# A change to a kernel

A Trainium2 kernel in Tile. Each change is traced through the code before it is run; then its result is given, and at the end why.

## The inputs

From the reference program:

~~~python
kernel_name = 'mk_conv_attn_hybrid_d4_conv_nchw96_8ba86c'
~~~

The reference program's inputs, by name, type and shape:

~~~text
x: float32 [4, 96, 64, 64]
L0_conv_ln_g: float32 [2, 96]
L0_conv_ln_b: float32 [2, 96]
L0_conv_in_w: float32 [2, 96, 384]
L0_conv_conv_w: float32 [2, 192, 4]
L0_conv_conv_b: float32 [2, 192]
L0_conv_xproj_w: float32 [2, 192, 38]
L0_conv_dt_w: float32 [2, 6, 192]
L0_conv_dt_b: float32 [2, 192]
L0_conv_A_log: float32 [2, 192, 16]
L0_conv_Dp: float32 [2, 192]
L0_conv_out_w: float32 [2, 192, 96]
L0_conv_gp_w: float32 [96, 96]
L0_conv_gp_b: float32 [96]
L0_conv_fus_w: float32 [96, 192]
L0_conv_fus_b: float32 [96]
L0_conv_bn_g: float32 [96]
L0_conv_bn_b: float32 [96]
L1_conv_conv_w: float32 [96, 1, 7, 7]
L1_conv_conv_b: float32 [96]
L1_conv_ln_g: float32 [96]
L1_conv_ln_b: float32 [96]
L1_conv_w1: float32 [96, 384]
L1_conv_b1: float32 [384]
L1_conv_w2: float32 [384, 96]
L1_conv_b2: float32 [96]
L1_conv_layer_scale: float32 [96, 1, 1]
L2_attn_Wqkv: float32 [96, 288]
L2_attn_bqkv: float32 [288]
L2_attn_Wff: float32 [96, 96]
L2_attn_bff: float32 [96]
L2_ffn_W1: float32 [384, 96]
L2_ffn_b1: float32 [384]
L2_ffn_W2: float32 [96, 384]
L2_ffn_b2: float32 [96]
L3_attn_w1: float32 [192, 96]
L3_attn_bn1_gamma: float32 [192]
L3_attn_bn1_beta: float32 [192]
L3_attn_bn1_mean: float32 [192]
L3_attn_bn1_var: float32 [192]
L3_attn_r: float32 [192, 192]
L3_attn_i: float32 [192, 192]
L3_attn_rb: float32 [192]
L3_attn_ib: float32 [192]
L3_attn_w2: float32 [96, 192]
L3_attn_bn2_gamma: float32 [96]
L3_attn_bn2_beta: float32 [96]
L3_attn_bn2_mean: float32 [96]
L3_attn_bn2_var: float32 [96]
L3_ffn_W1: float32 [384, 96]
L3_ffn_b1: float32 [384]
L3_ffn_W2: float32 [96, 384]
L3_ffn_b2: float32 [96]
~~~

## The kernel

This version passes the check below. Parts that the changes do not touch are left out, as marked.

~~~python
from contextlib import ExitStack
import numpy as np
import concourse.bass as bass
import concourse.tile as tile
from concourse import mybir
from concourse.masks import make_identity
F32 = mybir.dt.float32
F16 = mybir.dt.float16
F8 = mybir.dt.float8e5
BF16 = mybir.dt.bfloat16
AF = mybir.ActivationFunctionType
ALU = mybir.AluOpType
PSUM = bass.MemoryType.PSUM
DRAM = bass.MemoryType.DRAM
B, C, HW, L = 4, 96, 64, 4096
NT = B * L
T = 1024
NSC = L // T
MB = 512
EPS = 1e-5
DIN, NST, DTR = 192, 16, 6
HID = 384
N1, N2, NF = 128, 32, 192
ACT_EXP_LN = "natural_log_exp_and_others"
# ... lines 25 to 41 left out
class Net:
    def __init__(self, tc, ins, out):
        self.tc, self.nc, self.ins, self.out = tc, tc.nc, ins, out
    def v(self, name, j=0, w=1):
        a = V96[name][0] + j
        return self.vec[:, a : a + w]
    def v128(self, name, j=0, w=1):
        a = V128[name][0] + j
        return self.vec128[:, a : a + w]
    def rsqrt(self, pool, src, name):
        nc = self.nc
        p, n = src.shape
        r = pool.tile([p, n], F32, name=name, tag=name)
        nc.scalar.activation(r, src, AF.Sqrt, bias=self.eps[:p])
        nc.vector.reciprocal(r, r)
        return r
    def consts(self, ctx):
        tc, nc, ins = self.tc, self.nc, self.ins
        pool = ctx.enter_context(tc.tile_pool(name="const", bufs=1))
        self.cpool = pool
        self.vec = pool.tile([C, NV96], F32, name="vec")
        nc.sync.dma_start(self.vec, ins["vec96"])
        self.vec128 = pool.tile([128, NV128], F32, name="vec128")
        nc.sync.dma_start(self.vec128, ins["vec128"])
        self.ones = pool.tile([C, C], F32, name="ones")
        nc.vector.memset(self.ones, 1.0)
        self.eps = pool.tile([128, 1], F32, name="eps")
        nc.vector.memset(self.eps, EPS)
        self.ident = pool.tile([128, 128], F32, name="ident")
        make_identity(nc, self.ident)
        self.center = pool.tile([C, C], F32, name="center")
        nc.vector.tensor_scalar_add(self.center, self.ident[:C, :C], -1.0 / C)
        self.stats = pool.tile([C, NT // MB, 6], F32, name="stats")
        self.osc = pool.tile([C, 1], F32, name="osc")
        self.osh = pool.tile([C, 1], F32, name="osh")
    def layer0(self, dram, scratch):
        tc, nc, ins = self.tc, self.nc, self.ins
        x_in = ins["x"]
        with ExitStack() as ctx:
            cp = ctx.enter_context(tc.tile_pool(name="l0c", bufs=1))
            psum = ctx.enter_context(tc.tile_pool(name="l0p", bufs=2, space=PSUM))
            psum_x = ctx.enter_context(tc.tile_pool(name="l0x", bufs=2, space=PSUM))
            psum_y = ctx.enter_context(tc.tile_pool(name="l0y", bufs=2, space=PSUM))
            exp_ln = lambda: tc.keep_in_program_order(nc.scalar.preload_act_table_set(ACT_EXP_LN))
            exp_ln()
            def load(pool, name, shape, dtype=F32):
                t = pool.tile(shape, dtype, name=name)
                nc.sync.dma_start(t, ins[name])
                return t
            def small(rows, cols):
                return psum.tile([128, MB], F32, name="w_ps", tag="ps")[:rows, :cols]
            w_x = cp.tile([C + 1, 2, 4, DIN], F32, name="w_x")
            w_z = cp.tile([C + 1, 2, DIN], F32, name="w_z")
            sel_b = cp.tile([C, 4, 128], BF16, name="sel_bq")
            part = cp.tile([C, 2, C], BF16, name="partq")
            fo = cp.tile([128, 3, C], F32, name="fo")
            dp = cp.tile([128, 2, 3, 128], F32, name="dp")
            sel_r = load(cp, "sel_r", [128, 32])
            xproj = load(cp, "xproj", [128, 3, 2, 3 * 2 * NST + DTR])
            dtw = cp.tile([97 + DTR, 2, DIN], F32, name="dtw")
# ... lines 102 to 106 left out
            nega = cp.tile([128, 48], F32, name="nega")
            fbias = cp.tile([C, B], F32, name="fbias")
            pooled = cp.tile([C, B * NSC], F32, name="pooled")
            with tc.tile_pool(name="l0s", bufs=1) as wk:
# ... lines 111 to 114 left out
                one = wk.tile([1, C + 1], F32, name="one")
                nc.vector.memset(one, 1.0)
                rows = wk.tile([C + 1, 2 * 4 * DIN], F32, name="conv_taps")
# ... lines 118 to 122 left out
                bias = wk.tile([C + 1, 2, DIN], F32, name="conv_bias")
                nc.sync.dma_start(bias[C:], ins["conv_bias"])
                aug = wk.tile([C, C + 1], F32, name="aug")
                for i in range(2):
# ... lines 127 to 132 left out
                    nc.vector.tensor_add(w_x[C:, i, 3], w_x[C:, i, 3], bias[C:, i])
                    nc.vector.tensor_copy(w_z[:, i], ps[:, DIN:])
                    for p in range(3):
                        nc.vector.tensor_scalar_mul(dp[:, i, p], self.ident, self.v128("Dp", 3 * i + p))
# ... lines 137 to 143 left out
            wk = ctx.enter_context(tc.tile_pool(name="l0w", bufs=1))
            halo = cp.tile([C + 1, B, 2, 3], F32, name="halo")
            state = cp.tile([128, B, 2, 24], F32, name="state")
            n = cp.tile([C + 1, T + 3], F32, name="n")
            nc.vector.memset(n[C:], 1.0)
            dbl = cp.tile([97 + DTR, T], F32, name="dbl")
            nc.vector.memset(dbl[C:], 1.0)
            r3s = [cp.tile([C, T], BF16, name=f"r3{k}") for k in range(2)]
            for r3 in r3s:
                nc.vector.memset(r3, 0.0)
            xd = dram.tile([C, B, T], F32, name="xd")
            halves = [slice(a, a + MB) for a in range(0, T, MB)]
            AHEAD = 3
            def tile_ps(rows=C):
                return psum.tile([128, MB], F32, name="ps", tag="ps")[:rows]
            def mm(ps, w, rhs, start=True, stop=True, shift=0, **kw):
                for at in halves:
                    at_in = slice(at.start + shift, at.stop + shift)
                    nc.tensor.matmul(ps[:, at], w, rhs[:, at_in], start=start, stop=stop, **kw)
            both = [(at, slice(64 * q, 64 * q + 64)) for q, at in enumerate(halves)]
            def spread(ws, rhs, p):
                ps = tile_ps(128)
                for k, (w, shift) in enumerate(ws):
                    for at, rows in both:
                        nc.tensor.matmul(
                            ps[rows],
                            w[:, 64 * p : 64 * p + 64],
                            rhs[:, at.start + shift : at.stop + shift],
                            start=k == 0,
                            stop=k == len(ws) - 1,
                            skip_group_check=True,
                        )
                return ps
            def join(pss, w, x, start=True):
                for p in range(3):
                    for ps, (at, rows) in zip(pss, both):
                        nc.tensor.matmul(ps, w[rows, p], x[rows, p], start=start and p == 0, stop=p == 2)
            def exp_set():
                nc.scalar.preload_act_table_set(ACT_EXP_LN)
            def global_pool():
                for b in range(B):
                    for s in range(NSC):
                        xt = wk.tile([128, T + 1], F32, name="gp_x", tag="hs", bufs=9)[:C, :T]
                        nc.sync.dma_start(xt, x_in[b, :, s * T : (s + 1) * T])
                        k = b * NSC + s
                        nc.vector.reduce_sum(pooled[:, k : k + 1], xt, axis=mybir.AxisListType.X)
                    yield
                pool4 = cp.tile([C, B], F32, name="pool4")
                nc.vector.reduce_sum(pool4, pooled.rearrange("p (b s) -> p b s", b=B), axis=mybir.AxisListType.X)
                ps = small(C, B)
                nc.tensor.matmul(ps, gpw, pool4, start=True, stop=True)
                gp = cp.tile([C, B], F32, name="gp")
                nc.scalar.activation(gp, ps, AF.Relu, scale=1.0 / L, bias=self.v("gp_b"))
                yield
                ps = small(C, B)
                nc.tensor.matmul(ps, fus[:, 1, :], gp, start=True, stop=True)
                nc.scalar.activation(fbias, ps, AF.Identity, bias=self.v("fus_b"))
                yield
            def load_x(b, s, i):
                x = wk.tile([C, T], F32, name="x", tag="x", bufs=2)
                nc.sync.dma_start(x, xd[:, b] if i else x_in[b, :, s * T : (s + 1) * T])
                return x
            def first_stage(k):
                b, s, i = items[k]
                m = made[k]
                steps = {}
                def at_slot(t):
                    def keep(f):
                        steps.setdefault(t - 24, []).append(f)
                    return keep
                @at_slot(-10)
                def _():
                    m["xn"] = load_x(b, s, i)
                    if s == 0:
                        nc.gpsimd.memset(n[:, :3], 0.0)
                    else:
                        nc.gpsimd.tensor_copy(n[:, :3], halo[:, b, i])
                @at_slot(-6)
                def _():
                    m["ps"] = [tile_ps(), tile_ps()]
                    for at, ps in zip(halves, m["ps"]):
                        nc.tensor.matmul(ps, self.center, m["xn"][:, at], start=True, stop=True)
                @at_slot(-5)
                def _():
                    m["sq"] = wk.tile([C, T], F32, name="sq", tag="sq")
                    for at, ps in zip(halves, m["ps"]):
                        nc.scalar.activation(m["sq"][:, at], ps, AF.Square)
                        nc.scalar.copy(n[:C, 3 + at.start : 3 + at.stop], ps)
                @at_slot(-4)
                def _():
                    m["ps"] = [tile_ps(), tile_ps()]
                    for at, ps in zip(halves, m["ps"]):
                        nc.tensor.matmul(ps, self.ones, m["sq"][:, at], start=True, stop=True)
                @at_slot(-3)
                def _():
                    for ps in m["ps"]:
                        nc.scalar.activation(ps, ps, AF.Ln, scale=1.0 / C, bias=self.eps[:C])
                        nc.scalar.activation(ps, ps, AF.Exp, scale=-0.5)
                @at_slot(-2)
                def _():
                    for at, ps in zip(halves, m["ps"]):
                        x = n[:C, 3 + at.start : 3 + at.stop]
                        nc.vector.tensor_mul(x, x, ps)
                    if s < NSC - 1:
                        nc.gpsimd.tensor_copy(halo[:, b, i], n[:, T:])
                def parts_of(name, ws, rhs, slots, bufs):
                    def into(p, ps):
                        if p == 0:
                            m[name] = wk.tile([128, 3, MB], F32, name=name, tag=name, bufs=bufs)
                        nc.scalar.copy(m[name][:, p], ps)
                    for p, (t, out) in enumerate(slots):
                        at_slot(t)(lambda p=p: m.update({(name, p): spread(ws, rhs, p)}))
                        at_slot(out)(lambda p=p: into(p, m[name, p]))
                parts_of("xc", [(w_x[:, i, k], k) for k in range(4)], n, ((-1, 0), (0, 1), (2, 3)), 2)
                @at_slot(3)
                def _():
                    nc.scalar.activation(m["xc"], m["xc"], AF.Silu)
                    exp_set()
                nb = 6 * NST + DTR
                r3 = m["r3"] = r3s[k % 2]
                @at_slot(5)
                def _():
                    m["ps"] = [tile_ps(128), tile_ps(128)]
                    join([ps[:nb] for ps in m["ps"]], xproj[:, :, i], m["xc"])
                @at_slot(6)
                def _():
                    for at, ps in zip(halves, m["ps"]):
                        nc.scalar.copy(r3[:32, at], ps[:32])
                        nc.scalar.copy(dbl[:nb, at], ps[:nb])
                    cd = m["cd"] = dram.tile([2 * NST, T], F32, name="cd", tag="cd", bufs=2)
                    nc.sync.dma_start(cd, dbl[: 2 * NST])
                def less(r):
                    for at, ps in zip(halves, m["ps"]):
                        nc.tensor.matmul(ps[:C], part[:, r], r3[:, at], start=False, stop=True, skip_group_check=True)
                def next_part(r):
                    rows = slice(32 * r + 32, 32 * r + 64)
                    for at, ps in zip(halves, m["ps"]):
                        nc.scalar.copy(r3[rows, at], ps[rows])
                for r in range(2):
                    at_slot(7 + 2 * r)(lambda r=r: less(r))
                    at_slot(8 + 2 * r)(lambda r=r: next_part(r))
                parts_of("delta", [(dtw[:, i], 0)], dbl, ((10, 11), (10, 11), (11, 12)), 1)
                @at_slot(12)
                def _():
                    nc.scalar.activation(m["delta"], m["delta"], AF.Softplus)
                    exp_set()
                parts_of("z", [(w_z[:, i], 3)], n, ((16, 17), (16, 17), (17, 18)), 2)
                @at_slot(13)
                def _():
                    m["dd"] = dram.tile([DIN, T], F32, name="dd", tag="dd", bufs=2)
                    for at, rows in both:
                        nc.sync.dma_start(m["dd"].rearrange("(p c) t -> c p t", p=3)[:, :, at], m["delta"][rows])
                def du(p, n):
                    if p == 0:
                        m["ud"] = dram.tile([DIN, T], F32, name="ud", tag="ud", bufs=2)
                    of = slice(p, p + n)
                    u = wk.tile([128, 2, MB], F32, name="du", tag="du")[:, :n]
                    nc.gpsimd.tensor_mul(u, m["delta"][:, of], m["xc"][:, of])
                    to = m["ud"].rearrange("(p c) t -> c p t", p=3)[:, of]
                    for at, rows in both:
                        nc.sync.dma_start(to[:, :, at], u[rows])
                at_slot(14)(lambda: du(0, 1))
                at_slot(20)(lambda: du(1, 2))
                @at_slot(19)
                def _():
                    nc.scalar.activation(m["z"], m["z"], AF.Silu)
                    exp_set()
                for p in range(3):
                    for j in range(2):
                        at_slot((16, 24, 32)[p] + j)(lambda p=p, j=j: load_d(m, "dd", p, j))
                        at_slot((18, 26, 34)[p] + j)(lambda p=p, j=j: load_d(m, "ud", p, j))
                for g, t in ((0, 10), (1, 21), (3, 23), (2, 25)):
                    at_slot(t)(lambda g=g: load_c(m, g))
                at_slot(12)(lambda: load_b(m, 3))
                at_slot(15)(lambda: load_b(m, 2))
                return steps
            def load_s(made, name, row, bufs):
                t = wk.tile([128, T], F32, name=name, tag=name, bufs=bufs)
                for s4 in range(4):
                    nc.sync.dma_start(
                        t[32 * s4 : 32 * s4 + 32], made["cd"][row + s4 : row + s4 + 1].to_broadcast([32, T])
                    )
                return t
            def load_c(made, g):
                made["crep", g] = load_s(made, "crep", NST + 4 * g, 5)
            def load_b(made, g):
                made["brep", g] = load_s(made, f"brep{g}", 4 * g, g - 1)
            def load_d(made, k, p, j):
                t = wk.tile([128, T], F32, name=f"{k}b", tag=f"{k}b", bufs=4)
                row = 64 * p + 32 * j
                for s4 in range(4):
                    nc.sync.dma_start(t[32 * s4 : 32 * s4 + 32], made[k][row : row + 32])
                made[k, p, j] = t
            items = [(b, s, i) for s in range(NSC) for i in range(2) for b in range(B)]
            made = [{} for _ in items]
            eight = [(0, 0), (0, 1), (3, 0), (1, 1), (1, 0), (3, 1), (2, 0), (2, 1)]
            order = [(p, g, j) for p in range(3) for g, j in eight]
            pool_tiles = (2, 5, 7, 10, 13, 15, 18, 21)
            group_starts = (0, 3, 6, 8, 11, 14, 16, 19, 22)
            NTL = len(order)
            last = len(items) * NTL
            def on_pool(m):
                return m % NTL in pool_tiles
            def column(t):
                h, g, j = order[t]
                return (h * 2 + j) * 4 + g
            def rep(m):
                k, t = divmod(m, NTL)
                x = psum_x.tile([128, T], F32, name="rep", tag="xu")
                mm(x, sel_b[:, order[t][1], :], made[k]["r3"])
                u = psum_x.tile([128, T], F32, name="u", tag="xu")
                return x, u
            def exp(m):
                k, t = divmod(m, NTL)
                h, g, j = order[t]
                col = items[k][2] * 24 + column(t)
                if on_pool(m):
                    da = psum_x.tile([128, T], F32, name="dap", tag="xu")
                else:
                    da = wk.tile([128, T], F32, name="da", tag="da", bufs=AHEAD + 1)
                made[k]["da", t] = da
                nc.scalar.activation(da, made[k]["dd", h, j], AF.Exp, scale=nega[:, col : col + 1])
            def times_b(m):
                k, t = divmod(m, NTL)
                h, g, j = order[t]
                u = made[k]["u", t] = wk.tile([128, T], F32, name="up", tag="up", bufs=2)
                nc.gpsimd.tensor_mul(u, made[k]["ud", h, j], made[k]["brep", g])
            def scan(m, x, u):
                k, t = divmod(m, NTL)
                b, s, i = items[k]
                h, g, j = order[t]
                if on_pool(m):
                    u = made[k].pop(("u", t))
                else:
                    nc.vector.tensor_mul(u, made[k]["ud", h, j], x)
                hs = made[k]["hs", t] = wk.tile([128, T + 1], F32, name="hs", tag="hs", bufs=9)
                col = column(t)
                st = state[:, b, i, col : col + 1]
                nc.vector.tensor_tensor_scan(hs[:, 1:], made[k].pop(("da", t)), u, 0.0 if s == 0 else st, ALU.mult, ALU.add)
            def times_c(m):
                k, t = divmod(m, NTL)
                hs = made[k]["hs", t]
                nc.gpsimd.tensor_mul(hs[:, :T], hs[:, 1:], made[k]["crep", order[t][1]])
            def keep_state(m):
                k, t = divmod(m, NTL)
                b, s, i = items[k]
                col = column(t)
                if s < NSC - 1:
                    nc.scalar.copy(state[:, b, i, col : col + 1], made[k]["hs", t][:, T:])
            def start_y(k, p):
                y = made[k]["y", p] = psum_y.tile([128, MB], F32, name="y", tag="y")
                nc.tensor.matmul(y, dp[:, items[k][2], p], made[k]["xc"][:, p], start=True, stop=True)
            def sum_y(k, t0):
                for q, at in enumerate(halves):
                    for t in (t0, t0 + 1):
                        p, g, j = order[t]
# ... lines 400 to 408 left out
            def gate(k, p):
                z = made[k]["z"][:, p]
                nc.vector.tensor_mul(z, made[k]["y", p], z)
            def project(k):
                b, s, i = items[k]
                pss = made[k]["out"] = [tile_ps(), tile_ps()]
                for at, ps in zip(halves, pss):
                    w = fus[:, 0] if i else self.ident[:C, :C]
                    nc.tensor.matmul(ps, w, made[k]["x"][:, at], start=True, stop=False)
                join(pss, fo if i else out_w, made[k]["z"], start=False)
            def finish(k):
                b, s, i = items[k]
                o = wk.tile([C, T], F32, name="o", tag="sq")
                a = b * L + s * T
                for at, ps in zip(halves, made[k]["out"]):
                    if i == 0:
                        nc.scalar.copy(o[:, at], ps)
                    else:
                        nc.scalar.activation(o[:, at], ps, AF.Identity, bias=fbias[:, b : b + 1])
                        nc.vector.bn_stats(self.stats[:, (a + at.start) // MB, :], o[:, at])
                nc.sync.dma_start(scratch[:, a : a + T] if i else xd[:, b], o)
                made[k].clear()
            b_slots = {2: 5, 4: 7, 7: 10, 9: 13, 12: 15, 15: 18, 18: 21, 23: NTL + 2}
            engines = {mybir.EngineType.PE, mybir.EngineType.DVE, mybir.EngineType.Activation, mybir.EngineType.Pool}
            with tc.manual_schedule(engines=engines):
                gp = global_pool()
                stages = [first_stage(k) for k in range(len(items))]
                first = min(stages[0])
                for m in range(first, last + 17):
                    k, t = divmod(m, NTL)
                    if 0 <= m < last:
                        scan(m, *xu)
                    if 0 <= m + 1 < last:
                        if on_pool(m + 1):
                            exp(m + 1)
                        elif (t + 1) % NTL in group_starts:
                            xu = rep(m + 1)
                    if 0 <= m + AHEAD < last and not on_pool(m + AHEAD):
                        exp(m + AHEAD)
                    if 1 <= m <= last:
                        times_c(m - 1)
                    if 3 <= m < last + 3:
                        keep_state(m - 3)
                    if -1 <= m and t in b_slots and m - t + b_slots[t] < last:
                        times_b(m - t + b_slots[t])
                    for k0 in range(max(k - 1, 0), min(k + 1, len(items))):
                        at = m - NTL * k0
                        for p in range(3):
                            if at == 8 * p + 3:
                                start_y(k0, p)
                            if at - 8 * p in (4, 6, 8, 10):
                                sum_y(k0, at - 4)
                            if at == 8 * p + 11:
                                gate(k0, p)
                        if at == 34:
                            made[k0]["x"] = load_x(*items[k0])
                        if at == 39:
                            project(k0)
                        if at == 40:
                            finish(k0)
                    for k0 in range(max(k - 1, 0), min(k + 3, len(items))):
                        for f in stages[k0].get(m - NTL * k0, ()):
                            f()
                    if m in (-20, -17, -14, -11, 13, 14):
                        next(gp)
            mv = cp.tile([C, 2], F32, name="mv")
            nc.vector.bn_aggr(mv, self.stats)
            r = self.rsqrt(cp, mv[:, 1:2], "bn_r")
            nc.vector.tensor_mul(self.osc, r, self.v("bn_g"))
            nc.vector.tensor_mul(r, mv[:, 0:1], self.osc)
            nc.vector.tensor_sub(self.osh, self.v("bn_b"), r)
    def consts2(self, wk, small):
        tc, nc, ins = self.tc, self.nc, self.ins
        pool = self.pool2
        def load(name, shape, dtype=F32):
            t = pool.tile(shape, dtype, name=name)
            nc.sync.dma_start(t, ins[name])
            return t
        self.c_w1 = load("c_w1", [C, HID])
        self.c_w2 = load("c_w2", [128, 3, C])
        self.c_b1 = pool.tile([128, 3], F32, name="c_b1s")
        ps = small(128, 4)
# ... lines 491 to 496 left out
        ls = wk.tile([128, C], F32, name="ls_row")
# ... lines 498 to 500 left out
        self.c_b2 = pool.tile([C, 1], F32, name="c_b2s")
# ... lines 502 to 507 left out
        for k in ("f2", "f3"):
            a = wk.tile([C, HID], F32, name="w1raw", tag="raww1")
            nc.sync.dma_start(a, ins[f"{k}_w1"])
            w1 = pool.tile([C, HID], F8, name=f"{k}w1q")
            nc.vector.tensor_copy(w1, a, saturate=False)
            a = wk.tile([128, 3, C], F32, name="w2raw", tag="raww2")
            nc.sync.dma_start(a, ins[f"{k}_w2"])
            w2 = pool.tile([128, 3, C], F8, name=f"{k}w2q")
            nc.vector.tensor_copy(w2, a, saturate=False)
            b1 = pool.tile([128, 3], F32, name=f"{k}b1q")
            b2 = pool.tile([C, 1], F32, name=f"{k}b2q")
            for b, src in ((b1, self.v128(f"{k}_b1", 0, 3)), (b2, self.v(f"{k}_b2"))):
                q = wk.tile(list(b.shape), F8, name="bq", tag=f"bq{b.shape[0]}{k}")
# ... lines 521 to 524 left out
        rows = wk.tile([C + 1, 4, NF], F32, name="bn1_rows")
        nc.sync.dma_start(rows, ins["bn1_rows"].partition_broadcast(C + 1))
        s1 = wk.tile([C + 1, NF], F32, name="bn1_s")
# ... lines 528 to 531 left out
        shift = wk.tile([C + 1, NF], F32, name="bn1_b")
# ... lines 533 to 535 left out
        self.s2 = pool.tile([C, 1], F32, name="bn2_s")
        nc.vector.tensor_mul(self.s2, r, self.v("g2"))
        self.b2 = pool.tile([C, 1], F32, name="bn2_b")
        nc.vector.tensor_mul(self.b2, self.s2, self.v("m2"))
        nc.vector.tensor_sub(self.b2, self.v("be2"), self.b2)
        raw = wk.tile([C, NF], F32, name="a_w2raw")
        nc.sync.dma_start(raw, ins["a_w2"])
        gain = wk.tile([C, C], F32, name="bn2_d")
        nc.vector.tensor_scalar_mul(gain, self.ident[:C, :C], self.s2)
        self.a_w2 = pool.tile([C, 2, C], F32, name="a_w2s")
# ... lines 546 to 553 left out
    def layer1(self, scratch, t):
        tc, nc, ins = self.tc, self.nc, self.ins
        NR = L // 128
        GC = 4
        engines = {mybir.EngineType.PE, mybir.EngineType.DVE, mybir.EngineType.Activation, mybir.EngineType.Pool}
        with ExitStack() as ctx:
            xpool = ctx.enter_context(tc.tile_pool(name="l1x", bufs=1))
            xt = xpool.tile([128, C, B, NR + 4], F32, name="xt")
            cb = xpool.tile([C, 1], F32, name="cb")
            with (
                tc.manual_schedule(engines=engines),
                tc.tile_pool(name="l1a", bufs=1) as wk,
                tc.tile_pool(name="l1ap", bufs=1, space=PSUM) as psum,
            ):
                for at in (slice(0, 2), slice(NR + 2, NR + 4)):
                    nc.gpsimd.memset(xt[:, :, :, at], 0.0)
                def tokens(b, s):
                    at = slice(b * L + s * T, b * L + (s + 1) * T)
                    o = wk.tile([C, T], F32, name="o", tag="o", bufs=3)
                    nc.sync.dma_start(o, scratch[:, at])
                    xr = wk.tile([C, T], F32, name="xr", tag="xr", bufs=3)
                    nc.sync.dma_start(xr, ins["x"][b, :, s * T : (s + 1) * T])
                    nc.scalar.activation(o, o, AF.Identity, scale=self.osc, bias=self.osh)
                    nc.vector.tensor_add(t[:, at], o, xr)
                def turn(b, s):
                    for h in range(2):
                        ps = psum.tile([128, 4, C], F32, name="xt_ps", tag="xt", bufs=4)
                        for d in range(4):
                            a = b * L + s * T + (4 * h + d) * 128
                            nc.tensor.matmul(ps[:, d], t[:, a : a + 128], self.ident[:C, :C], start=True, stop=True)
                        r = 2 + s * (T // 128) + 4 * h
                        dst = xt[:, :, b, r : r + 4].rearrange("p c r -> p r c")
                        if h:
                            nc.vector.tensor_copy(dst, ps)
                        else:
                            nc.scalar.copy(dst, ps)
# ... lines 590 to 595 left out
                ps = psum.tile([128, 4, C], F32, name="cb_ps", tag="xt", bufs=4)[:C, 0, :1]
                nc.tensor.matmul(ps, self.center, self.v("c_b"), start=True, stop=True)
                nc.vector.tensor_copy(cb, ps)
                def load(g):
                    w = wk.tile([128, GC, 4, 128], F32, name="band", tag="band", bufs=3)
                    nc.sync.dma_start(w, ins["band"][g])
                    return w
                def outer(g):
                    x2 = wk.tile([128, 2 * GC, B, NR], F32, name="x2", tag="x2", bufs=3)
                    at = slice(g * 2 * GC, (g + 1) * 2 * GC)
                    nc.gpsimd.tensor_copy(x2[:64], xt[:64, at, :, 4:])
                    nc.gpsimd.tensor_copy(x2[64:], xt[64:, at, :, :NR])
                    return x2
                def small(rows, cols):
                    ps = psum.tile([128, 4, C], F32, name="w_ps", tag="xt", bufs=4)
                    return ps.rearrange("p a c -> p (a c)")[:rows, :cols]
                x2 = [outer(0)]
                for g in range(C // GC):
# ... lines 614 to 618 left out
                    ps = psum.tile([128, GC, B, NR], F32, name="cv_ps", tag="cv", bufs=4)
# ... lines 620 to 631 left out
            wk = ctx.enter_context(tc.tile_pool(name="l1w", bufs=1))
            psum = ctx.enter_context(tc.tile_pool(name="l1p", bufs=1, space=PSUM))
            acc, sq, xc, g = {}, {}, {}, {}
            def back(i):
                ps = psum.tile([C, 4, 128], F32, name="tp_ps", tag="tp")
                b, r = divmod(4 * i, NR)
                for d in range(4):
                    nc.tensor.matmul(ps[:, d], xt[:, :, b, 2 + r + d], self.ident, start=True, stop=True)
                acc[i] = wk.tile([C, MB], F32, name="acc", tag="acc", bufs=5)
                nc.vector.tensor_copy(acc[i], ps.rearrange("p r n -> p (r n)"))
            def centered(i):
                ps = psum.tile([C, MB], F32, name="xc_ps", tag="ln", bufs=2)
                nc.tensor.matmul(ps, self.center, acc.pop(i), start=True, stop=True)
                sq[i] = wk.tile([C, MB], F32, name="sq", tag="sq", bufs=6)
                nc.scalar.activation(sq[i], ps, AF.Square, bias=cb)
                xc[i] = wk.tile([C, MB], F32, name="xc", tag="xc", bufs=9)
                nc.vector.tensor_scalar_add(xc[i], ps, cb)
            def normed(i):
                ps = psum.tile([C, MB], F32, name="v_ps", tag="ln", bufs=2)
                nc.tensor.matmul(ps, self.ones, sq.pop(i), start=True, stop=True)
                rs = wk.tile([C, MB], F32, name="rs", tag="rs", bufs=3)
                nc.scalar.activation(rs, ps, AF.Ln, scale=1.0 / C, bias=self.eps[:C])
                nc.scalar.activation(rs, rs, AF.Exp, scale=-0.5)
                nc.gpsimd.tensor_mul(xc[i], xc[i], rs)
            def hidden(i):
                g[i] = wk.tile([128, 3, MB], F32, name="g", tag="g", bufs=3)
                n = xc.pop(i)
                for m in range(3):
                    ps = psum.tile([128, MB], F32, name="g_ps", tag="g", bufs=4)
                    nc.tensor.matmul(ps, self.c_w1[:, m * 128 : (m + 1) * 128], n, start=True, stop=True)
                    nc.scalar.activation(g[i][:, m, :], ps, AF.Gelu, bias=self.c_b1[:, m : m + 1])
            def out(i):
                ps = psum.tile([C, MB], F32, name="m_ps", tag="m")
                for m in range(3):
                    nc.tensor.matmul(ps, self.c_w2[:, m, :], g[i][:, m, :], start=m == 0, stop=m == 2)
                g.pop(i)
                td = t[:, i * MB : (i + 1) * MB]
                nc.vector.scalar_tensor_tensor(td, ps, self.c_b2, td, ALU.add, ALU.add)
# ... lines 670 to 690 left out
    def norm_steps(self, t, wk, psum):
        nc = self.nc
        xc, sq, rs = {}, {}, {}
        def center(i):
            a = i * MB % NT
            xc[i] = psum.tile([C, MB], F32, name="xc_ps", tag="xc", bufs=3)
            nc.tensor.matmul(xc[i], self.center, t[:, a : a + MB], start=True, stop=True)
            sq[i] = wk.tile([C, MB], F32, name="sq", tag="sq", bufs=3)
            nc.scalar.activation(sq[i], xc[i], AF.Square)
        def scale(i):
            ps = psum.tile([C, MB], F32, name="v_ps", tag="v")
            nc.tensor.matmul(ps, self.ones, sq.pop(i), start=True, stop=True)
            r = rs[i] = wk.tile([C, MB], F32, name="rs", tag="rs", bufs=3)
            nc.scalar.activation(r, ps, AF.Ln, scale=1.0 / C, bias=self.eps[:C])
            nc.scalar.activation(r, r, AF.Exp, scale=-0.5)
        def norm(i, out, **kw):
            nc.vector.tensor_mul(out, xc.pop(i), rs.pop(i), **kw)
        return center, scale, norm
    def layer2(self, t, h3):
        tc, nc = self.tc, self.nc
        NB = L // MB
        n = B * NB
        engines = {mybir.EngineType.PE, mybir.EngineType.DVE, mybir.EngineType.Activation, mybir.EngineType.Pool}
        with ExitStack() as ctx:
            wk = ctx.enter_context(tc.tile_pool(name="l2w", bufs=1))
            psum = ctx.enter_context(tc.tile_pool(name="l2p", bufs=1, space=PSUM))
# ... lines 717 to 722 left out
            for k in range(2):
                h = wk.tile([C + 1, L], F32, name=f"h{k}")
# ... lines 725 to 727 left out
            def block(i):
                b, s = divmod(i, NB)
                return hs[b % 2][:, s * MB : (s + 1) * MB]
            def turn(i):
                h = block(i)
                ps = psum.tile([128, 4, C + 1], F32, name="ht_ps", tag="ht")
                for d in range(4):
                    nc.tensor.matmul(
                        ps[:, d], h[:, d * 128 : (d + 1) * 128], self.ident[: C + 1, : C + 1], start=True, stop=True
                    )
                ht[i] = wk.tile([128, 4, C + 1], F32, name="ht", tag="hts", bufs=2)
                nc.scalar.copy(ht[i], ps)
            def products(i):
                b, s = divmod(i, NB)
                if s == 0:
                    gram[b] = psum.tile([C + 1, C + 1], F32, name="gram", tag="gram")
                h = ht.pop(i)
                for d in range(4):
                    nc.tensor.matmul(
                        gram[b], h[:, d], h[:, d], start=s == 0 and d == 0, stop=s == NB - 1 and d == 3
                    )
            def small(w, x, rows, name):
                ps = psum.tile([C + 1, C], F32, name="small_ps", tag="small")[:rows]
                nc.tensor.matmul(ps, w, x, start=True, stop=True)
                r = wk.tile([C + 1, C], F32, name=name, tag=name, bufs=2)[:rows]
                return r, ps
            def weights(b):
                m = {}
                def one():
                    m["g"] = wk.tile([C + 1, C + 1], F32, name="grams", tag="grams")
                    nc.scalar.copy(m["g"], gram.pop(b))
                def two():
                    m["p"], ps = small(m["g"], self.wkv[:, :C], C + 1, "gk")
                    nc.scalar.copy(m["p"], ps)
                def three():
                    m["m"], ps = small(self.wkv[:, C:], m["p"], C, "kv")
                    nc.vector.tensor_mul(m["m"], ps, self.mask)
                def four():
                    m["w"], ps = small(m["m"], self.wff, C, "mw")
                    nc.scalar.copy(m["w"], ps)
                def five():
                    g[b], ps = small(self.wqt, m["w"], C + 1, "g")
                    nc.scalar.copy(g[b], ps)
                return [one, two, three, four, five]
            def out(i):
                ps = psum.tile([C, MB], F32, name="o_ps", tag="o")
                nc.tensor.matmul(ps, g[i // NB], block(i), start=True, stop=True)
                td = t[:, i * MB : (i + 1) * MB]
                nc.vector.scalar_tensor_tensor(td, ps, self.v("bff"), td, ALU.add, ALU.add)
# ... lines 777 to 809 left out
    def ffn_steps(self, k, t, wk, psum, tags, out=None):
# ... lines 811 to 813 left out
        def xq(i):
            x[i] = wk.tile([C, MB], F8, name="xq", tag="xq", bufs=2)
            return x[i]
        def hidden(i):
            xi = x.pop(i)
            q = hq[i] = wk.tile([128, 3, MB], F8, name="hq", tag="hq", bufs=3)
            for m in range(3):
                ps = psum.tile([128, MB], F32, name="h_ps", tag=tags[m])
                nc.tensor.matmul(ps, w1[:, m * 128 : (m + 1) * 128], xi, start=True, stop=True)
                y = wk.tile([128, MB], F16, name="y", tag="y", bufs=4)
                nc.scalar.copy(y, ps)
                y2 = wk.tile([128, MB], F16, name="y2", tag="y2", bufs=4)
                nc.vector.tensor_scalar(y2, y, b1[:, m : m + 1], 0.0, ALU.add, ALU.max)
                nc.gpsimd.tensor_copy(q[:, m, :], y2, saturate=False)
        def project(i):
            ps = psum.tile([C, MB], F32, name="y_ps", tag=tags[3])
            q = hq.pop(i)
            for m in range(3):
                nc.tensor.matmul(ps, w2[:, m, :], q[:, m], start=m == 0, stop=m == 2)
            z = wk.tile([C, MB], F16, name="z", tag="z", bufs=2)
            nc.vector.tensor_copy(z, ps)
            z2 = wk.tile([C, MB], F16, name="z2", tag="z2", bufs=2)
            nc.vector.tensor_scalar_add(z2, z, b2)
            td = t[:, i * MB : (i + 1) * MB]
            nc.gpsimd.tensor_add(td, td, z2)
            if out is not None:
                b, s = divmod(i, L // MB)
                nc.sync.dma_start(out[b, :, s * MB : (s + 1) * MB], td)
        return hidden, project, xq
    def qffn(self, t, k, out):
# ... lines 844 to 846 left out
        with ExitStack() as ctx:
            wk = ctx.enter_context(tc.tile_pool(name=f"{k}w", bufs=2))
            psum = ctx.enter_context(tc.tile_pool(name=f"{k}p", bufs=1, space=PSUM))
# ... lines 850 to 864 left out
    def fourier(self, dram, t, h):
        tc, nc, ins = self.tc, self.nc, self.ins
        CG, G, K1 = 24, 6, 65
        PER = CG // G
        units = [(b, half) for b in range(B) for half in range(2)]
        its = [(u, g) for u in range(len(units)) for g in range(0, CG, G)]
        with ExitStack() as ctx:
            wk = ctx.enter_context(tc.tile_pool(name="fw", bufs=1))
            pln = ctx.enter_context(tc.tile_pool(name="fp", bufs=1, space=PSUM))
# ... lines 874 to 877 left out
            def misc(rows):
                return pln.tile([128, MB], F32, name="m_ps", tag="m", bufs=2)[:rows]
            def norm1(b, a, kept):
                ps = misc(C)
                x = t[:, b * L + a : b * L + a + MB]
                nc.tensor.matmul(ps, self.ones, x, start=True, stop=True)
                nc.vector.scalar_tensor_tensor(h[:C, a : a + MB], ps, -1.0 / C, x, ALU.mult, ALU.add)
                kept[a] = wk.tile([C, MB], F32, name="ln_sq", tag="sq", bufs=2)
                nc.scalar.activation(kept[a], h[:C, a : a + MB], AF.Square)
            def norm2(a, kept):
                ps = misc(C)
                nc.tensor.matmul(ps, self.ones, kept.pop(a), start=True, stop=True)
                rs = wk.tile([C, MB], F32, name="ln_rs", tag="rs")
                nc.scalar.activation(rs, ps, AF.Ln, scale=1.0 / C, bias=self.eps[:C])
                nc.scalar.activation(rs, rs, AF.Exp, scale=-0.5)
                nc.gpsimd.tensor_mul(h[:C, a : a + MB], h[:C, a : a + MB], rs)
            def norm(b):
                kept = {}
                steps = [lambda a=a: norm1(b, a, kept) for a in range(0, L, MB)]
                steps2 = [lambda a=a: norm2(a, kept) for a in range(0, L, MB)]
                order = steps[:1]
                for one, two in zip(steps[1:], steps2):
                    order += [one, two]
                return order + steps2[-1:]
            def w1(b, n):
                if n == 0:
                    for half in range(2):
                        hh[2 * b + half] = wk.tile([N1, CG, N2, 4], F32, name="hh", tag="hh", bufs=3)
# ... lines 906 to 914 left out
            def over_n1(i):
                u, g = its[i]
                ps = pln.tile([128, 2, MB], F32, name="s1_ps", tag="s1")
# ... lines 918 to 921 left out
                for k in range(2):
                    p = wk.tile([128, G, 2, K1], F32, name=f"p{k}", tag=f"p{k}")
# ... lines 924 to 929 left out
                f[i] = wk.tile([128, 2, G, K1], F32, name="f", tag="f", bufs=2)
                for r in range(2):
                    nc.gpsimd.tensor_add(f[i][:, r], pp[0][:, :, r, :], pp[1][:, :, 1 - r, :])
            def over_n2(i):
# ... lines 934 to 937 left out
                xr, xi = (pln.tile([128, MB], F32, name=f"x{r}_ps", tag=f"x{r}")[:, : G * K1] for r in "ri")
# ... lines 939 to 942 left out
                ec = wk.tile([128, 2, G, K1], F32, name="ec", tag="ec")
# ... lines 944 to 949 left out
                v = av[i] = wk.tile([128, 4, G, K1], F32, name="av", tag="av", bufs=2)
# ... lines 951 to 958 left out
            def fold(i):
# ... lines 960 to 962 left out
                z = zz[i] = wk.tile([128, G, 3, K1 - 1], F32, name="zz", tag="zz", bufs=2)
                if g == 0:
                    z64[u] = wk.tile([128, 2, CG], F32, name="z64", tag="z64", bufs=2)
# ... lines 966 to 973 left out
            def over_k2(i):
                u, g = its[i]
                z = zz.pop(i)
                if g == 0:
                    bt[u] = wk.tile([N1, N2, C], F32, name="bt", tag="bt", bufs=2)
                for e in range(0, G, 3):
                    ps = pln.tile([N1, 3, 128], F32, name="i1_ps", tag="i1", bufs=2)
# ... lines 981 to 988 left out
            def row64(u):
                ps = misc(CG)[:, :128]
                for k in range(2):
                    nc.tensor.matmul(ps, z64[u][:, k], self.dft64[:, k], start=k == 0, stop=k == 1)
                r = wk.tile([CG, N2, 4], F32, name="r64", tag="r64", bufs=2)
                nc.scalar.copy(r, ps.rearrange("p (n c) -> p n c", c=4))
                d = dram.tile([1, N2 * C], F32, name="d64", tag="d64", bufs=2)
                nc.sync.dma_start(d.rearrange("o (n g c) -> g (o n) c", n=N2, c=4), r)
                nc.sync.dma_start(bt[u][64:65].rearrange("p n c -> p (n c)"), d)
            def over_k1(u, n, kept):
                gt = wk.tile([N1, 4, N1], F32, name="gt", tag="gt", bufs=2)
                nc.sync.dma_start(gt, ins["idft"][:, n : n + 4])
                ps = misc(C).rearrange("p (n a) -> p n a", n=4)
                for d in range(4):
                    nc.tensor.matmul(ps[:, d], bt[u][:, n + d], gt[:, d], start=True, stop=True)
                kept[u, n] = wk.tile([C, MB], F32, name="ys", tag="ys", bufs=2)
                nc.scalar.copy(kept[u, n], ps.rearrange("p n a -> p (n a)"))
            def w2(u, n, kept):
                b, half = units[u]
                ps = misc(C)
                nc.tensor.matmul(ps, self.a_w2[:, half, :], kept.pop((u, n)), start=True, stop=True)
                ps = ps.rearrange("p (n a) -> p n a", n=4)
                td = ft[b][:, n : n + 4]
                if half == 0:
                    nc.vector.scalar_tensor_tensor(td, ps, self.b2, td, ALU.add, ALU.add)
                else:
                    nc.vector.tensor_add(td, td, ps)
# ... lines 1016 to 1055 left out
def build(tc, ins, out):
    net = Net(tc, ins, out)
    with ExitStack() as ctx:
        dram = ctx.enter_context(tc.tile_pool(name="dram", bufs=1, space=DRAM))
        scratch = dram.tile([C, NT], F32, name="scratch")
        net.consts(ctx)
        net.layer0(dram, scratch)
        net.pool2 = ctx.enter_context(tc.tile_pool(name="const2", bufs=1))
        tp = ctx.enter_context(tc.tile_pool(name="t", bufs=1))
        t = tp.tile([C, NT], F32, name="t")
        net.layer1(scratch, t)
        with tc.tile_pool(name="h3", bufs=1) as hp:
            h = hp.tile([C + 1, L], F32, name="h")
# ... lines 1069 to 1071 left out
def _parts(a):
    return np.concatenate([np.moveaxis(a.reshape(3, 64, *a.shape[1:]), 0, 1)] * 2)
# ... lines 1074 to 1113 left out
def _bands(w):
    y, x = np.meshgrid(np.arange(2), np.arange(HW), indexing="ij")
    y, x = y.reshape(-1), x.reshape(-1)
    dx = x[:, None] - x[None] + 3
    bands = np.zeros((C, 4, 128, 128), np.float32)
    for k, pairs in enumerate(((-1,), (0,), (1,), (-2, 2))):
        for j in pairs:
            dy = 2 * j + y[:, None] - y[None] + 3
            p, q = np.nonzero((dy >= 0) & (dy < 7) & (dx >= 0) & (dx < 7))
            bands[:, k, p, q] = w[:, dy[p, q], dx[p, q]]
    return bands.reshape(C // 4, 4, 4, 128, 128).transpose(0, 3, 1, 2, 4)
def _lay_out(i):
# ... lines 1126 to 1143 left out
    for k, v in (("rd", np.diagonal(a["r"])), ("id", np.diagonal(a["i"])), ("rb", a["rb"]), ("ib", a["ib"])):
        v128[k] = np.tile(v.reshape(48, 4).T, (32, 1))
# ... lines 1146 to 1181 left out
def kernel(**inputs):
# ... lines 1183 to 1186 left out
    ins = {
        k: nc.dram_tensor(f"in_{k}", v.shape, mybir.dt.from_np(v.dtype), kind="ExternalInput").ap()
        for k, v in arrays.items()
    }
    out = nc.dram_tensor("out", (B, C, L), F32, kind="ExternalOutput").ap()
# ... lines 1192 to 1196 left out
~~~

## The check

Each version is built for the chip and then run in the instruction-level simulator with its race detector on. The run must end, and the outputs must be finite and agree with the reference within bounds. A version can fail by a data race, a semaphore race, a deadlock, NaN or inf, wrong values, a read of memory that it has not written, or a refusal by the build. The simulator fills memory that was never written with NaN and refuses most reads of bytes that still belong to an earlier tile. Tile gives a tile its slot at its first write; tiles of one tag take their slots in the order in which the code first writes them, while other ready work may be reordered; a deadlock over slots is found when the kernel is built.

## Change 1, to the kernel above

~~~diff
--- before.py
+++ after.py
@@ -211,35 +211,35 @@
                     def keep(f):
                         steps.setdefault(t - 24, []).append(f)
                     return keep
-                @at_slot(-10)
+                @at_slot(-11)
                 def _():
                     m["xn"] = load_x(b, s, i)
                     if s == 0:
                         nc.gpsimd.memset(n[:, :3], 0.0)
                     else:
                         nc.gpsimd.tensor_copy(n[:, :3], halo[:, b, i])
-                @at_slot(-6)
+                @at_slot(-7)
                 def _():
                     m["ps"] = [tile_ps(), tile_ps()]
                     for at, ps in zip(halves, m["ps"]):
                         nc.tensor.matmul(ps, self.center, m["xn"][:, at], start=True, stop=True)
-                @at_slot(-5)
+                @at_slot(-6)
                 def _():
                     m["sq"] = wk.tile([C, T], F32, name="sq", tag="sq")
                     for at, ps in zip(halves, m["ps"]):
                         nc.scalar.activation(m["sq"][:, at], ps, AF.Square)
                         nc.scalar.copy(n[:C, 3 + at.start : 3 + at.stop], ps)
-                @at_slot(-4)
+                @at_slot(-5)
                 def _():
                     m["ps"] = [tile_ps(), tile_ps()]
                     for at, ps in zip(halves, m["ps"]):
                         nc.tensor.matmul(ps, self.ones, m["sq"][:, at], start=True, stop=True)
-                @at_slot(-3)
+                @at_slot(-4)
                 def _():
                     for ps in m["ps"]:
                         nc.scalar.activation(ps, ps, AF.Ln, scale=1.0 / C, bias=self.eps[:C])
                         nc.scalar.activation(ps, ps, AF.Exp, scale=-0.5)
-                @at_slot(-2)
+                @at_slot(-3)
                 def _():
                     for at, ps in zip(halves, m["ps"]):
                         x = n[:C, 3 + at.start : 3 + at.stop]
@@ -254,7 +254,7 @@
                     for p, (t, out) in enumerate(slots):
                         at_slot(t)(lambda p=p: m.update({(name, p): spread(ws, rhs, p)}))
                         at_slot(out)(lambda p=p: into(p, m[name, p]))
-                parts_of("xc", [(w_x[:, i, k], k) for k in range(4)], n, ((-1, 0), (0, 1), (2, 3)), 2)
+                parts_of("xc", [(w_x[:, i, k], k) for k in range(4)], n, ((-2, 0), (-1, 1), (1, 3)), 2)
                 @at_slot(3)
                 def _():
                     nc.scalar.activation(m["xc"], m["xc"], AF.Silu)
@@ -287,23 +287,23 @@
                 def _():
                     nc.scalar.activation(m["delta"], m["delta"], AF.Softplus)
                     exp_set()
-                parts_of("z", [(w_z[:, i], 3)], n, ((16, 17), (16, 17), (17, 18)), 2)
+                parts_of("z", [(w_z[:, i], 3)], n, ((12, 13), (13, 14), (13, 14)), 3)
                 @at_slot(13)
                 def _():
                     m["dd"] = dram.tile([DIN, T], F32, name="dd", tag="dd", bufs=2)
                     for at, rows in both:
                         nc.sync.dma_start(m["dd"].rearrange("(p c) t -> c p t", p=3)[:, :, at], m["delta"][rows])
-                def du(p, n):
+                def du(p):
                     if p == 0:
                         m["ud"] = dram.tile([DIN, T], F32, name="ud", tag="ud", bufs=2)
-                    of = slice(p, p + n)
-                    u = wk.tile([128, 2, MB], F32, name="du", tag="du")[:, :n]
+                    of = slice(p, p + 1)
+                    u = wk.tile([128, 1, MB], F32, name="du", tag="du")
                     nc.gpsimd.tensor_mul(u, m["delta"][:, of], m["xc"][:, of])
                     to = m["ud"].rearrange("(p c) t -> c p t", p=3)[:, of]
                     for at, rows in both:
                         nc.sync.dma_start(to[:, :, at], u[rows])
-                at_slot(14)(lambda: du(0, 1))
-                at_slot(20)(lambda: du(1, 2))
+                for p in range(3):
+                    at_slot(14 + 3 * p)(lambda p=p: du(p))
                 @at_slot(19)
                 def _():
                     nc.scalar.activation(m["z"], m["z"], AF.Silu)
@@ -314,7 +314,7 @@
                         at_slot((18, 26, 34)[p] + j)(lambda p=p, j=j: load_d(m, "ud", p, j))
                 for g, t in ((0, 10), (1, 21), (3, 23), (2, 25)):
                     at_slot(t)(lambda g=g: load_c(m, g))
-                at_slot(12)(lambda: load_b(m, 3))
+                at_slot(19)(lambda: load_b(m, 3))
                 at_slot(15)(lambda: load_b(m, 2))
                 return steps
             def load_s(made, name, row, bufs):
@@ -327,7 +327,7 @@
             def load_c(made, g):
                 made["crep", g] = load_s(made, "crep", NST + 4 * g, 5)
             def load_b(made, g):
-                made["brep", g] = load_s(made, f"brep{g}", 4 * g, g - 1)
+                made["brep", g] = load_s(made, f"brep{g}", 4 * g, 1)
             def load_d(made, k, p, j):
                 t = wk.tile([128, T], F32, name=f"{k}b", tag=f"{k}b", bufs=4)
                 row = 64 * p + 32 * j
@@ -418,23 +418,26 @@
                 join(pss, fo if i else out_w, made[k]["z"], start=False)
             def finish(k):
                 b, s, i = items[k]
-                o = wk.tile([C, T], F32, name="o", tag="sq")
-                a = b * L + s * T
+                o = made[k]["x"]
                 for at, ps in zip(halves, made[k]["out"]):
                     if i == 0:
                         nc.scalar.copy(o[:, at], ps)
                     else:
                         nc.scalar.activation(o[:, at], ps, AF.Identity, bias=fbias[:, b : b + 1])
-                        nc.vector.bn_stats(self.stats[:, (a + at.start) // MB, :], o[:, at])
+                a = b * L + s * T
                 nc.sync.dma_start(scratch[:, a : a + T] if i else xd[:, b], o)
-                made[k].clear()
+            def keep_stats(k):
+                b, s, i = items[k]
+                a = b * L + s * T
+                for at in halves:
+                    nc.vector.bn_stats(self.stats[:, (a + at.start) // MB, :], made[k]["x"][:, at])
             b_slots = {2: 5, 4: 7, 7: 10, 9: 13, 12: 15, 15: 18, 18: 21, 23: NTL + 2}
             engines = {mybir.EngineType.PE, mybir.EngineType.DVE, mybir.EngineType.Activation, mybir.EngineType.Pool}
             with tc.manual_schedule(engines=engines):
                 gp = global_pool()
                 stages = [first_stage(k) for k in range(len(items))]
                 first = min(stages[0])
-                for m in range(first, last + 17):
+                for m in range(first, last + 19):
                     k, t = divmod(m, NTL)
                     if 0 <= m < last:
                         scan(m, *xu)
@@ -464,8 +467,10 @@
                             made[k0]["x"] = load_x(*items[k0])
                         if at == 39:
                             project(k0)
-                        if at == 40:
+                        if at == 41:
                             finish(k0)
+                        if at == 42 and items[k0][2]:
+                            keep_stats(k0)
                     for k0 in range(max(k - 1, 0), min(k + 3, len(items))):
                         for f in stages[k0].get(m - NTL * k0, ()):
                             f()
~~~

### Trace

1. The diff, in order.
- `first_stage`: `load_x` and the halo fill move from slot -10 to -11, and the five layer-norm steps each move one slot earlier. Touched: tags `x` (2), `sq` (1), `ps` (PSUM, 2) and tile `n`.
- `xc` slots become ((-2,0),(-1,1),(1,3)), using tag `ps`.
- `z` slots become ((12,13),(13,14),(13,14)), with `z` buffers going from 2 to 3.
- `du` is split into three single-part steps at slots 14, 17 and 20, and its tile shrinks to [128,1,MB].
- `load_b(m, 3)` moves from slot 12 to 19, and `brep3` buffers go from 2 to 1.
- `finish` writes into `made[k]["x"]` instead of a new `sq` tile. `bn_stats` moves to `keep_stats`, and `clear()` goes.
- The loop end becomes last+19, `finish` runs at 41, and `keep_stats` at 42.

2. Timing rule. `steps.setdefault(t - 24, [])` together with `stages[k0].get(m - NTL * k0)` runs slot t of item k at m = 24k + t - 24. Hence `first` = -35. At m=-35, k=-2 and k0 covers only 0, so item 0 starts. Item 1 starts at m=-11, where k=-1 and k0 covers 0 and 1. Item k starts at 24k-35, where the window index is k-2, inside `k + 3`. No step is skipped.

3. Is `n` overwritten while `z` of the previous item still reads it? For item k-1, the `z` spreads at slots 12 and 13 fall at m=24k-36 and 24k-35. They read columns 3 to 1026 (shift 3). Item k writes `n[:, :3]` at 24k-35, on other columns, and writes columns 3 onward at slot -6, which is 24k-30. The reads are emitted first, and Tile tracks the write-after-read. The halo is saved at slot -3 after the multiply, before the next fill at 24k-11. `n` closes.

4. Tag `x`, two slots. In a window, the residual load comes at offset 10 and the first-stage load at offset 13, so they alternate. The residual of item k lives from 24k+34 to its store at +41 and `keep_stats` at +42. The next residual comes at 24k+58. The first-stage tile is last read by the centre matmul at slot -7, four steps after its load. `finish` overwrites `x` after `project` at 39 read it, a tracked write-after-read. `xd[:, b]` is written by item k-4 at 24k-55 and read at 24k-35. This also holds.

5. `brep3`, one slot: the `g=3` pool tiles are 2, 5, 10, 13, 18 and 21. By `b_slots`, the last `times_b` (tile 21) is emitted at t=18 of item k. The load for item k+1 is at 24k+19. Its first use, tile 2, is at 24k+23. Load follows last use, so no cycle arises. For `brep2`, the last use is tile 15 at t=12 and the load is at 15.

6. `z`, `du`, space and tail. `z` of item k is live from slot 13 to `project` at slot 63. Items k+1 and k+2 allocate at 37 and 61, and k+3 at 85, so three slots suffice. `du` parts are stored at 14, 17 and 20, ahead of the `ud` loads at 18, 26 and 34. `delta` is next rewritten at slot 35. SBUF bytes per partition: `z` +6144, `brep3` -4096, `du` -2048, total 0. The last item (31) finishes at last+17 and keeps stats at last+18, both within the range. `keep_stats` still finds `made[k]["x"]`, since `clear()` is gone.

7. Tag `ps`, two one-bank PSUM slots, in steady state by m mod 24:
- Offset 5: the xproj pair, last read by `next_part(1)` at 10.
- Offset 10: delta0 and delta1, copied out at 11.
- Offset 11: delta2, after those copies, copied out at 12.
- Offset 12: z0, copied out at 13.
- Offset 13: z1 and z2, after `into(0)`, copied out at 14.
- Offset 15: the `project` pair, read by `finish` at 17.
- Offset 17: the centre pair, emitted after `finish` because the stage loop comes later in the body. ACT reads it at 18.
- Offset 19: the ones pair, read until 21.
- Offsets 22, 23 and 1: xc0, xc1 and xc2. xc0 is copied out at 0, before xc2.

Each reuse follows the emission of its release, so the steady state has no cycle.

8. Who else uses tag `ps` inside the loop? `global_pool` does, through `small`, which ends in `tag="ps"`. Its calls are `if m in (-20, -17, -14, -11, 13, 14): next(gp)`, placed after the stage loop. The first four calls consume the four `b` yields. The fifth, at m=13, runs `ps = small(C, B)`, the `gpw` matmul, then `nc.scalar.activation(gp, ps, AF.Relu, ...)`.

9. What holds `ps` at that point? At m=13, k=0 and k0 covers 0, 1 and 2. For k0=1, 13-24=-11, which is slot 13. Its list holds, in order, `into(0)` of z, spread z1, spread z2, then `dd`. After it, z1 and z2 of item 1 hold both slots, and their `nc.scalar.copy(m[name][:, p], ps)` is registered at slot 14, which is m=14. The old `z` slots at 16 and 17 left both slots free here, as delta2 was copied at 12.

10. Can the pool matmul get a slot? It is the third `ps` tile, after z1 and z2 in tag order, so it needs z1 released by ACT's `into(1)`. The ACT order in the code is: Relu of `gp` (m=13), then later `into(1)` and `into(2)` (m=14). Under `tc.manual_schedule(engines=engines)`, whose set contains `Activation` and `PE`, these engines follow the code's order. The Relu waits for the PE matmul, the matmul waits for z1's slot, and that slot waits for `into(1)`, queued behind the Relu. The Trainium skill gives ScalarE as strict FIFO, so nothing at run time steps past the Relu either. The cycle stands. The second `small` at m=14 comes after the copies in emission and adds nothing.

11. Could anything break the cycle? `psum` is opened with `bufs=2`, and `rep` and `y` live in other pools. Only a reordering of ACT's stream would help, and the manual schedule names that engine.

12. Weighing. The data accesses examined are ordered, with no race or stale read found. The one fault is the slot cycle at m=13 among z1, z2 and the global-pool matmul. It does not depend on timing and would be met when the kernel is built. The remaining doubt is whether the manual schedule fully fixes ACT order. The forecast is a deadlock.

Verdict before the run: it deadlocks (chance of passing: 12 in 100).

### Result

The version deadlocked.

~~~text
DeadlockException: Deadlock detected!
Tile w_ps_731 (needed by I-732, InstMatmult from kernel.py::194) is waiting for a slot of tag 'ps' of pool 'l0p' (bufs=2); all of that tag's slots are held by ps_717, ps_720.
Tile ddb_802 (needed by I-803, InstDMACopy from kernel.py::335) is waiting for a slot of tag 'ddb' (without tag= or offset=, a tile's tag is its name) of pool 'l0w' (bufs=4); all of that tag's slots are held by ddb_486, ddb_610, ddb_628, ddb_784.
Tile brep3_852 (needed by I-853, InstDMACopy from kernel.py::323) is waiting for a slot of tag 'brep3' (without tag= or offset=, a tile's tag is its name) of pool 'l0w' (bufs=1); all of that tag's slots are held by brep3_408.
Tile crep_892 (needed by I-893, InstDMACopy from kernel.py::323) is waiting for a slot of tag 'crep' (without tag= or offset=, a tile's tag is its name) of pool 'l0w' (bufs=5); all of that tag's slots are held by crep_306, crep_427, crep_452, crep_491, crep_660.
Tile x_1220 (needed by I-1221, InstDMACopy from kernel.py::204) is waiting for a slot of tag 'x' (without tag= or offset=, a tile's tag is its name) of pool 'l0w' (bufs=2); all of that tag's slots are held by x_1135, x_726.
If the tiles on a line above must be live at the same time, raise bufs= for their tag or give some of them another tag.
  line 1197, in kernel: with tile.TileContext(nc) as tc:
~~~

## Trying a fix

Steps 9 and 10 found it: `w_ps_731` is the `gpw` product of m=13, and `ps_717` and `ps_720` are z1 and z2, copied out only at m=14. The product must follow those copies; moving its call keeps the new z slots and the PSUM count.

~~~diff
--- before.py
+++ after.py
@@ -475,5 +475,5 @@
                         for f in stages[k0].get(m - NTL * k0, ()):
                             f()
-                    if m in (-20, -17, -14, -11, 13, 14):
+                    if m in (-20, -17, -14, -11, 14, 15):
                         next(gp)
             mv = cp.tile([C, 2], F32, name="mv")
~~~

At m=14 the stage loop emits both z copies before the call, so the Relu stands behind them. At m=15 item 1 makes no `ps` tile and no item projects yet. `fbias` is first read at m=137. The other waiting tags, `ddb`, `brep3`, `crep` and `x`, have their releases emitted before their loads, so their lines look like consequences. No space is added; a second fault hidden behind this one is the remaining risk. Chance of passing: 90 in 100.

The patched version passed the check.

The run bears out the slot order; the patched version was not run on a chip. The patch cures the cycle: both calls still run, each one m later, before the centre pair at m=17, and all of change 1 stays. "The product must follow those copies" is too strong: by the printed lines a call at m=12, where z0 alone holds a `ps` slot, would do too. That place was not run.

## Why change 1 failed

The rule: under a fixed engine order, the instruction that frees a slot must not stand, on its own engine, behind one that waits for that slot, directly or through another engine. It comes from the code, the message and `tc.manual_schedule`. In the starting kernel the first `z` spreads of item 1 came at m=16 and the last delta tile was copied out at m=12, so both slots were free at m=13 and 14.

On a chip. The build stops while the instructions are being ordered, so no program exists and nothing reaches a chip.

The trace in hindsight. The forecast of a deadlock was right. Step 10 decided it, joining the third `ps` tile to the Activation order. The result settles the doubt left in step 12, whether the manual schedule holds Activation to the written order. The patched version keeps every edit of change 1 and passes, so the closings of steps 4 to 6 on `x`, `brep3`, `z` and `du` stand under this check. Step 7 listed the steady state only, and the fault lay in one-time work outside it, which step 8 brought in.

To carry over. When a step that takes slots of a shared tag is moved under a manual schedule, list every other user of that tag at the new iteration, one-time side work such as `next(gp)` included, and check that the copies freeing the slots are written before that user's own consumer on the same engine.
